# Overlap rework around the patch-layout round trip, the row stacking for the mixed 3×3 convolution, and the order of side work near the second norm

A Trainium2 kernel in raw Bass, reviewed for correctness before it was run.

## The reference

~~~python
import numpy as np
import jax
import jax.numpy as jnp
def _softmax(x, axis=-1):
    return jax.nn.softmax(x, axis=axis)
def _gelu(x):
    return jax.nn.gelu(x, approximate=True)
def _silu(x):
    return jax.nn.silu(x)
def _sigmoid(x):
    return jax.nn.sigmoid(x)
def _layernorm(x, axis=-1, eps=1e-05):
    m = jnp.mean(x, axis=axis, keepdims=True)
    v = jnp.var(x, axis=axis, keepdims=True)
    return (x - m) / jnp.sqrt(v + eps)
def _scatter_add(tgt, idx, src, axis=0):
    return tgt.at[idx].add(src)
def _segment_sum(src, seg, n):
    return jax.ops.segment_sum(src, seg, n)
kernel_name = 'mk_conv_preact_d4_conv_nchw64_r2_d1e8b8'
def setup_inputs(seed: int=0):
    np.random.seed(seed)
    _w = jnp.asarray
    def _rec_inputs():
        import jax
        import jax.numpy as jnp
        _gk = jax.random.key(seed)
        x = 7.22e-05 + 1 * jax.random.normal(jax.random.fold_in(_gk, 1), (32, 32, 32, 32), jnp.float32)
        return x
    x = _rec_inputs()
    def _L0_conv_setup():
        import jax, jax.numpy as jnp
        import numpy as np
        PS = 8
        E = 8
        def patchify(x, ps):
            B, C, h, w = x.shape
            nv, nh = (h // ps, w // ps)
            xp = jnp.pad(x, ((0, 0), (0, 0), (1, 1), (1, 1)))
            k = ps + 2
            iv = jnp.arange(nv)[:, None] * ps + jnp.arange(k)[None, :]
            ih = jnp.arange(nh)[:, None] * ps + jnp.arange(k)[None, :]
            win = xp[:, :, iv[:, None, :, None], ih[None, :, None, :]]
            return win.reshape(B * nv * nh, C, k, k)
        def unpatchify(y, h, w, ps):
            y = y[:, :, 1:-1, 1:-1]
            nv, nh = (h // ps, w // ps)
            C = y.shape[1]
            p = y.reshape(-1, C, nv * nh, ps * ps)
            B = p.shape[0]
            p = p.transpose(0, 1, 3, 2)
            p = p.reshape(B, C, ps, ps, nv, nh)
            p = p.transpose(0, 1, 4, 2, 5, 3)
            return p.reshape(B, C, h, w)
        key = jax.random.key(seed)
        k1, k2, k3 = jax.random.split(key, 3)
        C = 32
        x = jax.random.normal(k1, (32, C, 32, 32), dtype=jnp.float32)
        Wg = jax.random.normal(k2, (C, E), dtype=jnp.float32) * 0.05
        bg = jnp.zeros((E,), dtype=jnp.float32)
        Wexp = jax.random.normal(k3, (E, C, C, 3, 3), dtype=jnp.float32) * 0.05
        bexp = jnp.zeros((E, C), dtype=jnp.float32)
        return {'x': x, 'Wg': Wg, 'bg': bg, 'Wexp': Wexp, 'bexp': bexp}
    _L0_conv_all = _L0_conv_setup()
    _L0_conv_in = {k: v for k, v in _L0_conv_all.items() if k in ('Wg', 'bg', 'Wexp', 'bexp')}
    del _L0_conv_all
    def _L1_conv_setup():
        import jax, jax.numpy as jnp
        import numpy as np
        B, C_IN, H, W = (32, 32, 64, 64)
        C_OUT, E, K = (32, 4, 3)
        key = jax.random.key(seed)
        k1, k2, k3, k4 = jax.random.split(key, 4)
        x = jax.random.normal(k1, (B, C_IN, H, W), dtype=jnp.float32)
        w_route = jax.random.normal(k2, (E, C_IN), dtype=jnp.float32) * (1.0 / np.sqrt(C_IN))
        b_route = jax.random.normal(k3, (E,), dtype=jnp.float32) * 0.01
        fan_in = C_IN * K * K
        w_experts = jax.random.normal(k4, (E, C_OUT, C_IN, K, K), dtype=jnp.float32) * (1.0 / np.sqrt(fan_in))
        return {'x': x, 'w_route': w_route, 'b_route': b_route, 'w_experts': w_experts}
    _L1_conv_all = _L1_conv_setup()
    _L1_conv_in = {k: v for k, v in _L1_conv_all.items() if k in ('w_route', 'b_route', 'w_experts')}
    del _L1_conv_all
    def _L2_conv_setup():
        import jax, jax.numpy as jnp
        import numpy as np
        NUM_EMBEDDINGS = 512
        EMBEDDING_DIM = 32
        COMMITMENT_COST = 0.25
        key = jax.random.key(seed)
        k1, k2 = jax.random.split(key)
        B, D, H, W = (32, EMBEDDING_DIM, 32, 32)
        inputs = jax.random.normal(k1, (B, D, H, W), dtype=jnp.float32)
        lim = 1.0 / NUM_EMBEDDINGS
        codebook = jax.random.uniform(k2, (NUM_EMBEDDINGS, EMBEDDING_DIM), dtype=jnp.float32, minval=-lim, maxval=lim)
        return {'inputs': inputs, 'codebook': codebook}
    _L2_conv_all = _L2_conv_setup()
    _L2_conv_in = {k: v for k, v in _L2_conv_all.items() if k in ('codebook',)}
    del _L2_conv_all
    def _L3_conv_setup():
        import jax, jax.numpy as jnp
        import numpy as np
        K = 3
        def _bilinear_sample_one(img, px, py):
            C, H, W = img.shape
            x0 = jnp.floor(px)
            y0 = jnp.floor(py)
            x1 = x0 + 1.0
            y1 = y0 + 1.0
            wx1 = px - x0
            wx0 = 1.0 - wx1
            wy1 = py - y0
            wy0 = 1.0 - wy1
            def tap(xi, yi, w):
                valid = (xi >= 0) & (xi <= W - 1) & (yi >= 0) & (yi <= H - 1)
                xc = jnp.clip(xi, 0, W - 1).astype(jnp.int32)
                yc = jnp.clip(yi, 0, H - 1).astype(jnp.int32)
                v = img[:, yc, xc]
                return v * (w * valid)[None]
            return tap(x0, y0, wx0 * wy0) + tap(x1, y0, wx1 * wy0) + tap(x0, y1, wx0 * wy1) + tap(x1, y1, wx1 * wy1)
        key = jax.random.key(seed)
        k1, k2, k3 = jax.random.split(key, 3)
        N, C_in, C_out, H, W = (8, 32, 32, 64, 64)
        inputs = jax.random.normal(k1, (N, C_in, H, W), dtype=jnp.float32)
        w_grid = jax.random.normal(k2, (2 * K * K, C_in), dtype=jnp.float32) * 0.01
        b_grid = jnp.zeros((2 * K * K,), dtype=jnp.float32)
        w_conv = jax.random.normal(k3, (C_out, C_in, K, K), dtype=jnp.float32) / np.sqrt(C_in * K * K)
        return {'inputs': inputs, 'w_grid': w_grid, 'b_grid': b_grid, 'w_conv': w_conv}
    _L3_conv_all = _L3_conv_setup()
    _L3_conv_in = {k: v for k, v in _L3_conv_all.items() if k in ('w_grid', 'b_grid', 'w_conv')}
    del _L3_conv_all
    return {'x': x, 'L0_conv_Wg': _L0_conv_in['Wg'], 'L0_conv_bg': _L0_conv_in['bg'], 'L0_conv_Wexp': _L0_conv_in['Wexp'], 'L0_conv_bexp': _L0_conv_in['bexp'], 'L1_conv_w_route': _L1_conv_in['w_route'], 'L1_conv_b_route': _L1_conv_in['b_route'], 'L1_conv_w_experts': _L1_conv_in['w_experts'], 'L2_conv_codebook': _L2_conv_in['codebook'], 'L3_conv_w_grid': _L3_conv_in['w_grid'], 'L3_conv_b_grid': _L3_conv_in['b_grid'], 'L3_conv_w_conv': _L3_conv_in['w_conv']}
def reference(x, L0_conv_Wg, L0_conv_bg, L0_conv_Wexp, L0_conv_bexp, L1_conv_w_route, L1_conv_b_route, L1_conv_w_experts, L2_conv_codebook, L3_conv_w_grid, L3_conv_b_grid, L3_conv_w_conv):
    import jax
    import jax.numpy as jnp
    def _L0_conv_ref(x, Wg, bg, Wexp, bexp):
        import jax, jax.numpy as jnp
        import numpy as np
        PS = 8
        E = 8
        def patchify(x, ps):
            B, C, h, w = x.shape
            nv, nh = (h // ps, w // ps)
            xp = jnp.pad(x, ((0, 0), (0, 0), (1, 1), (1, 1)))
            k = ps + 2
            iv = jnp.arange(nv)[:, None] * ps + jnp.arange(k)[None, :]
            ih = jnp.arange(nh)[:, None] * ps + jnp.arange(k)[None, :]
            win = xp[:, :, iv[:, None, :, None], ih[None, :, None, :]]
            return win.reshape(B * nv * nh, C, k, k)
        def unpatchify(y, h, w, ps):
            y = y[:, :, 1:-1, 1:-1]
            nv, nh = (h // ps, w // ps)
            C = y.shape[1]
            p = y.reshape(-1, C, nv * nh, ps * ps)
            B = p.shape[0]
            p = p.transpose(0, 1, 3, 2)
            p = p.reshape(B, C, ps, ps, nv, nh)
            p = p.transpose(0, 1, 4, 2, 5, 3)
            return p.reshape(B, C, h, w)
        B, C, H, W = x.shape
        v_pad = PS - H % PS
        h_pad = PS - W % PS
        x = jnp.pad(x, ((0, 0), (0, 0), (0, v_pad), (0, h_pad)))
        h, w = (x.shape[2], x.shape[3])
        patched = patchify(x, PS)
        feat = patched.mean(axis=(2, 3))
        logits = feat @ Wg + bg
        probs = jax.nn.softmax(logits, axis=-1)
        routing = jax.nn.one_hot(jnp.argmax(logits, axis=-1), E, dtype=probs.dtype) * probs
        def expert(w_, b_):
            y = jax.lax.conv_general_dilated(patched, w_, (1, 1), 'SAME', dimension_numbers=('NCHW', 'OIHW', 'NCHW'))
            return jax.nn.relu(y + b_[None, :, None, None])
        outs = jax.vmap(expert)(Wexp, bexp)
        combined = jnp.einsum('ne,encij->ncij', routing, outs)
        y = unpatchify(combined, h, w, PS)
        return y[:, :, :H, :W]
    def _L1_conv_ref(x, w_route, b_route, w_experts):
        import jax, jax.numpy as jnp
        import numpy as np
        B, C_IN, H, W = (32, 32, 64, 64)
        C_OUT, E, K = (32, 4, 3)
        pooled = jnp.mean(x, axis=(2, 3))
        routing = jax.nn.sigmoid(pooled @ w_route.T + b_route)
        w_mixed = jnp.einsum('be,eoihw->boihw', routing, w_experts)
        def conv_one(xi, wi):
            return jax.lax.conv_general_dilated(xi[None], wi, window_strides=(1, 1), padding='SAME', dimension_numbers=('NCHW', 'OIHW', 'NCHW'))[0]
        y = jax.vmap(conv_one)(x, w_mixed)
        return y
    def _L2_conv_ref(inputs, codebook):
        import jax, jax.numpy as jnp
        import numpy as np
        NUM_EMBEDDINGS = 512
        EMBEDDING_DIM = 32
        COMMITMENT_COST = 0.25
        x = jnp.transpose(inputs, (0, 2, 3, 1))
        input_shape = x.shape
        flat = x.reshape(-1, EMBEDDING_DIM)
        distances = jnp.sum(flat * flat, axis=1, keepdims=True) + jnp.sum(codebook * codebook, axis=1) - 2.0 * flat @ codebook.T
        indices = jnp.argmin(distances, axis=1)
        quantized = codebook[indices].reshape(input_shape)
        quantized = x + jax.lax.stop_gradient(quantized - x)
        return jnp.transpose(quantized, (0, 3, 1, 2))
    def _L3_conv_ref(inputs, w_grid, b_grid, w_conv):
        import jax, jax.numpy as jnp
        import numpy as np
        K = 3
        def _bilinear_sample_one(img, px, py):
            C, H, W = img.shape
            x0 = jnp.floor(px)
            y0 = jnp.floor(py)
            x1 = x0 + 1.0
            y1 = y0 + 1.0
            wx1 = px - x0
            wx0 = 1.0 - wx1
            wy1 = py - y0
            wy0 = 1.0 - wy1
            def tap(xi, yi, w):
                valid = (xi >= 0) & (xi <= W - 1) & (yi >= 0) & (yi <= H - 1)
                xc = jnp.clip(xi, 0, W - 1).astype(jnp.int32)
                yc = jnp.clip(yi, 0, H - 1).astype(jnp.int32)
                v = img[:, yc, xc]
                return v * (w * valid)[None]
            return tap(x0, y0, wx0 * wy0) + tap(x1, y0, wx1 * wy0) + tap(x0, y1, wx0 * wy1) + tap(x1, y1, wx1 * wy1)
        N, C, H, W = inputs.shape
        k = K
        off = jnp.einsum('nchw,oc->nohw', inputs, w_grid) + b_grid[None, :, None, None]
        off = off.transpose(0, 2, 3, 1).reshape(N, H, W, k, k, 2)
        base_x = jnp.linspace(-1.0, 1.0, W)
        base_y = jnp.linspace(-1.0, 1.0, H)
        koff_x = jnp.linspace(-(k - 1) / (W - 1), (k - 1) / (W - 1), k)
        koff_y = jnp.linspace(-(k - 1) / (H - 1), (k - 1) / (H - 1), k)
        gx = base_x[None, None, :, None, None] + koff_x[None, None, None, None, :] + off[..., 0]
        gy = base_y[None, :, None, None, None] + koff_y[None, None, None, :, None] + off[..., 1]
        gx = gx.transpose(0, 1, 3, 2, 4).reshape(N, H * k, W * k)
        gy = gy.transpose(0, 1, 3, 2, 4).reshape(N, H * k, W * k)
        px = (gx + 1.0) * 0.5 * (W - 1)
        py = (gy + 1.0) * 0.5 * (H - 1)
        sampled = jax.vmap(_bilinear_sample_one)(inputs, px, py)
        out = jax.lax.conv_general_dilated(sampled, w_conv, window_strides=(k, k), padding='VALID', dimension_numbers=('NCHW', 'OIHW', 'NCHW'))
        return out
    def _gn(v, G=32, eps=1e-05):
        B_, C_, H_, W_ = v.shape
        g = v.reshape(B_, G, C_ // G, H_, W_)
        m = jnp.mean(g, axis=(2, 3, 4), keepdims=True)
        s = jnp.var(g, axis=(2, 3, 4), keepdims=True)
        return ((g - m) / jnp.sqrt(s + eps)).reshape(v.shape)
    def _ln_c(v, eps=1e-06):
        m = jnp.mean(v, axis=1, keepdims=True)
        s = jnp.var(v, axis=1, keepdims=True)
        return (v - m) / jnp.sqrt(s + eps)
    def _ln_t(v, eps=1e-05):
        m = jnp.mean(v, axis=-1, keepdims=True)
        s = jnp.var(v, axis=-1, keepdims=True)
        return (v - m) / jnp.sqrt(s + eps)
    def _to_tokens(v):
        B_, C_, H_, W_ = v.shape
        return v.reshape(B_, C_, H_ * W_).transpose(0, 2, 1)
    def _from_tokens(t, like):
        B_, C_, H_, W_ = like.shape
        return t.transpose(0, 2, 1).reshape(B_, C_, H_, W_)
    x = x + _L0_conv_ref(_gn(x), L0_conv_Wg, L0_conv_bg, L0_conv_Wexp, L0_conv_bexp)
    x = x + _L1_conv_ref(_gn(x), L1_conv_w_route, L1_conv_b_route, L1_conv_w_experts)
    x = x + _L2_conv_ref(_gn(x), L2_conv_codebook)
    x = x + _L3_conv_ref(_gn(x), L3_conv_w_grid, L3_conv_b_grid, L3_conv_w_conv)
    return x
_drawn_inputs = setup_inputs
def setup_inputs(seed=0):
    import zlib
    import numpy as np
    out = dict(_drawn_inputs(seed))
    spreads = {'L0_conv_bg': (0.0, 0.1), 'L0_conv_bexp': (0.0, 0.644), 'L3_conv_b_grid': (0.0, 0.1)}
    factors = {'L1_conv_w_route': 64.0, 'L1_conv_b_route': 8.0, 'L2_conv_codebook': 57.51}
    for name, (base, spread) in spreads.items():
        noise = np.random.default_rng([zlib.crc32(name.encode()), seed]).standard_normal(out[name].shape)
        drawn = base * np.exp(spread * noise) if base else spread * noise
        out[name] = jnp.asarray(drawn.astype(out[name].dtype))
    for name, factor in factors.items():
        out[name] = (out[name] * factor).astype(out[name].dtype)
    return out
~~~

## The kernel before

This version passed the check below.

Parts that the change does not touch are left out, as marked.

~~~python
from contextlib import ExitStack
import numpy as np
import concourse.bass as bass
from concourse import mybir
ALU = mybir.AluOpType
ACT = mybir.ActivationFunctionType
AX = mybir.AxisListType
F32 = mybir.dt.float32
U32 = mybir.dt.uint32
BF16 = mybir.dt.bfloat16
F16 = mybir.dt.float16
B, C, H, W = 32, 32, 32, 32
PIX = H * W
IMG = 4
GROUPS = B // IMG
P = IMG * C
PS = 8
NV = H // PS + 1
PATCHES = NV * NV
WIN = PS + 2
G0 = NV * PS + 2
WROW = WIN * WIN
CUT = PS * WIN
E0 = 8
ROWN = NV * PS * PS
E1 = 4
G1 = W + 2
TAPS = 9
BLK = 4
NBLK = W // BLK
XB = 4
KC = NBLK // XB
XW = BLK + 1
SET = IMG
HALVES = 2
HELD = 4
TURNED = 3
DENSE = 3
STRUNG = HALVES * DENSE
FETCHED = TAPS - STRUNG
TENTS = 3
SPREADS = 4
FETCHES = 3
SHIFT = 14
ZCUTS = 2
CORNERS = 4
TX = W + 2
TY = H + 1
FLATS = 4
EIGHTH = W // 4
CODES = 512
CCH = CODES // 128
TILES = PIX // 128
CHUNKS = TILES
TC = TAPS * C
PARTK = TC // 3
EPS = 1e-5
EXPERT = 3 * C * 3 * C
PICK = EXPERT // 2
ITEMS = PATCHES * IMG
SLICES = 3
XS = IMG * NV * CUT
SLICE = XS + IMG * NV * 3 * C
KEPT = 4
SLICED = 16 * (3 * IMG + 1)
GROUP_TILES = 32
SCORE_HALVES = 20
WHOLE = float(3 << 22)
FAR = 35.0
MIDDLE = FAR * (NBLK - 1) / 2 + (H + 1) / 2
PARTS = 3
INPUTS = ["x", "Wg", "bg", "Wexp", "bexp", "w_route", "b_route", "w_mix", "codebook", "codebook_t",
          "w_grid", "b_grid", "w_conv", "ident", "gate_of", "ones",
          "code_at", "first_rank", "grid", "row_at", "column_at"]
def build(nc, A):
    ctx = ExitStack()
    with ctx:
        def sb(name, shape, dt=F32):
            return ctx.enter_context(nc.sbuf_tensor(name, shape, dt))
        def bank(name):
            return ctx.enter_context(nc.psum_tensor(name, [128, 512], F32))
        def sem(name):
            return ctx.enter_context(nc.semaphore(name))
# ... lines 84 to 90 left out
        bg = sb("bg_sb", [ITEMS, E0])
        wmix = sb("wmix", [3 * C, E1, 3 * C])
        wroute = sb("wroute", [128, IMG, E1])
        broute = sb("broute", [128, E1])
        cb2 = sb("cb2", [128, CODES])
        negone = sb("negone", [C, 1])
# ... lines 97 to 113 left out
        w0 = [a[0:3 * C, XS:].rearrange("p (n i d o) -> p n i d o", i=IMG, d=3, o=C) for a in slices]
        win = arena[:, 0:PATCHES * WROW].rearrange("p (n s) -> p n s", s=WROW)
        pairs = sb("pairs", [128, IMG, EIGHTH, 2, C])
        zrow = arena[0:96, PICK:PICK + ZCUTS * 128].rearrange("p (m n) -> p m n", m=ZCUTS)
        raw = arena[:, 2 * SLICE:].rearrange("p (k i n) -> p k i n", k=KC, i=IMG)
        wsum = sb("wsum", [128, PATCHES])
        feat = sb("feat", [ITEMS, C])
        feat_t = sb("feat_t", [C, ITEMS])
# ... lines 122 to 124 left out
        first_expert = sb("first_expert", [IMG * NV, NV, 2], U32)
        rt_t = sb("rt_t", [2 * E0, PATCHES, IMG])
        gb = sb("gb", [128, 2, PATCHES])
        yc_sb = sb("yc", [128, NV * ROWN])
        yc = yc_sb[:]
        yb = arena[:, SLICE:SLICE + NV * ROWN]
        xp1 = sb("xp1", [128, G1 * G1])
        sm1 = sb("sm1", [128, 4, IMG, E1])
        mix = sb("mix", [3 * C, IMG, 3 * C])
        xn2_sb = sb("xn2", [128, PIX + W])
# ... lines 135 to 162 left out
        tent = sb("tent", [128, TENTS, KC, STRUNG, 128])
        xs1 = arena[0:3 * C, 2560:2560 + IMG * H * G1].rearrange("p (i n) -> p i n", i=IMG)
        picked = arena[0:ITEMS, 0:PICK]
        first_picked = [tent[:].rearrange("p u c d n -> p (u c d n)")[0:ITEMS, 0:PICK],
# ... lines 167 to 175 left out
        PO = PT[:, 384:512]
        PP = [P0, P1, P2, P3, P4]
        STRIPS = [P3, P5, P6]
        SCORES = [P0, P1]
        CELLS = [P2, P4]
        w_dram = nc.dram_tensor("picked_weights", [ITEMS, 2, PICK], F32).ap()
        win_dram = nc.dram_tensor("windows", [IMG, C * PATCHES, WROW], F32).ap()
        sum_dram = nc.dram_tensor("window_means", [IMG, C * PATCHES], F32).ap()
        y_dram = nc.dram_tensor("y_patches", [IMG, C * PATCHES, PS * PS], F32).ap()
        z_dram = [nc.dram_tensor(f"z_rows_{h}", [TILES * IMG, STRUNG * 128], F32).ap() for h in range(2)]
        pairs_dram = [nc.dram_tensor(f"row_pairs_{h}", [IMG * TY * TX, 2 * C], F32).ap() for h in range(2)]
# ... lines 187 to 200 left out
        first_named = sem("first_named")
        first_in = [sem(f"first_in{v}") for v in range(NV)]
        first_out = [sem(f"first_out{v}") for v in range(NV)]
        wsum_ready = sem("wsum_ready")
        wsum_out = sem("wsum_out")
        feat_loaded = sem("feat_loaded")
        feat_turned = sem("feat_turned")
        feat_sb = sem("feat_sb")
        logit_ready = sem("logit_ready")
        diff_ready = sem("diff_ready")
        exp_ready = sem("exp_ready")
        route_ready = sem("route_ready")
        route_t = sem("route_t")
        route_t_sb = sem("route_t_sb")
        gate_done = sem("gate_done")
        gate_ready = sem("gate_ready")
        conv0_done = sem("conv0_done")
        conv0_read = sem("conv0_read")
        yc_done = sem("yc_done")
        y_out = [sem(f"y_out{i}") for i in range(IMG)]
        y_in = sem("y_in")
        pooled = sem("pooled")
        xn1_ready = sem("xn1_ready")
        stacked = [sem(f"stacked{n}") for n in range(2)]
        rlog_ready = sem("rlog_ready")
        z_ready = sem("z_ready")
        ez_ready = sem("ez_ready")
        bd_ready = sem("bd_ready")
        conv1_done = sem("conv1_done")
        x2_ready = sem("x2_ready")
        xn2_ready = sem("xn2_ready")
        staged2 = sem("staged2")
        score_done = sem("score_done")
        score_read = sem("score_read")
        code_ready = sem("code_ready")
        diag_ready = sem("diag_ready")
        spelt_done = sem("spelt_done")
        spelt_sb = sem("spelt_sb")
        onehot_ready = sem("onehot_ready")
        q_done = sem("q_done")
        q_read = sem("q_read")
        xn3_ready = sem("xn3_ready")
        off_done = sem("off_done")
        cells_t = sem("cells_t")
        cells_sb = sem("cells_sb")
        rows_ready = sem("rows_ready")
        columns_ready = sem("columns_ready")
# ... lines 248 to 275 left out
        PLACE = {}
        reached = -SHIFT
        for name, many in (("row0", 5), ("row1", 5), ("row2", 5), ("row3", 5), ("y", 5), ("features", 1), ("pool", 4),
                           ("mix", 2), ("conv1", 1), ("norm2", 2), ("scores", SCORE_HALVES), ("spell", 1), ("pick", 1),
                           ("norm3", 2), ("rows", 2), ("near", 3)):
            PLACE[name] = (reached, reached + many)
# ... lines 282 to 286 left out
        ALL = GROUPS * GROUP_TILES
        LEFT = HALVES * (ALL - GROUP_TILES) - SHIFT
        ON_POOL = {"features": (0,), "pool": (0,), "mix": (0,), "conv1": (0,), "norm2": (0,)}
# ... lines 290 to 297 left out
        POOL_SUMS = [0]
# ... lines 299 to 307 left out
        MOST = (NV - 1) * NV
# ... lines 309 to 313 left out
        def _(sp):
# ... lines 315 to 330 left out
            def spread_rows(N):
# ... lines 332 to 339 left out
                sp.dma_start(zs[:, N % SPREADS, :],
                             bass.AP(src.tensor, src.offset + STRUNG * 128 * n, [[0, 128], [1, STRUNG * 128]])
                             ).then_inc(spread_in[N % SPREADS], 16)
            def load_picture(b):
# ... lines 344 to 349 left out
                for q in range(XB):
                    for k in range(KC):
                        x = BLK * (XB * k + q) + 1
                        sp.dma_start(raw[H * q:H * (q + 1), k],
                                     bass.AP(src.tensor, src.offset + 2 * C * (IMG * TX + x),
                                             [[IMG * TX * 2 * C, H], [TX * 2 * C, IMG], [1, XW * 2 * C]])
                                     ).then_inc(picture_loaded[q], 16)
            def pair_top(b):
                dst = pairs_dram[b % 2]
                for i in range(IMG):
                    sp.dma_start(bass.AP(dst.tensor, dst.offset + 2 * C * (TX * i + 1) + C,
                                         [[EIGHTH * 2 * C, 4], [2 * C, EIGHTH], [1, C]]),
                                 pairs[0:4, i, :, 0]).then_inc(top_out[b % 2], 16)
# ... lines 363 to 370 left out
                if n == 21:
                    store(b, 0)
            def features_out(k):
                sp.wait_ge(wsum_ready, k + 1)
                sp.dma_start(sum_dram.rearrange("i (c n) -> (i c) n", c=C), wsum[:]).then_inc(wsum_out, 16)
            def features_in(k):
                sp.wait_ge(wsum_out, 16 * (k + 1))
                sp.dma_start(feat[:], sum_dram.rearrange("i (n c) -> n i c", c=C)).then_inc(feat_loaded, 16)
            def windows(k):
                sp.wait_ge(win_ready, k + 1)
                if k > 0:
                    sp.wait_ge(sliced[0], SLICED * 2 * k)
                    sp.wait_ge(sliced[1], SLICED * 2 * k)
                    sp.wait_ge(sliced[2], SLICED * k)
                for i in range(IMG):
                    sp.dma_start(win_dram[i].rearrange("(c n) s -> c (n s)", c=C),
                                 win[C * i:C * (i + 1)].rearrange("p n s -> p (n s)")).then_inc(win_out[i], 16)
            def store_weights(k, h):
                sp.wait_ge(w_picked[h], 16 * k)
                sp.dma_start(w_dram[:, h, :], picked).then_inc(w_out, 16)
            def stack_rows(g):
                sp.wait_ge(xn1_ready, g + 1)
                for i in range(IMG):
                    for dy in range(3):
                        sp.dma_start(xs1[C * dy:C * (dy + 1), i], xp1[C * i:C * (i + 1), G1 * dy:G1 * (dy + H)]
                                     ).then_inc(stacked[i // 2], 16)
            def load_slice(k, v):
                if v >= SLICES:
                    sp.wait_ge(conv0_done, NV * k + v - SLICES + 1)
                elif v == 0:
                    for i in range(IMG):
                        sp.wait_ge(win_out[i], 16 * (k + 1))
                    if k > 0:
                        sp.wait_ge(w_out, 16 * 2 * k)
                        sp.wait_ge(conv0_done, NV * k - 1)
                elif v == 2 and k > 0:
                    sp.wait_ge(rows_out, 16 * k)
                s = v % SLICES
                for i in range(IMG):
                    a = win_dram[i].rearrange("(p c) s -> c p s", c=C)[:, NV * v:NV * (v + 1)]
                    for dy in range(3):
                        sp.dma_start(xs0[s][C * dy:C * (dy + 1), i], a[:, :, dy * WIN:dy * WIN + CUT]
                                     ).then_inc(sliced[s], 16)
                if k > 0:
                    sp.dma_start(w0[s].rearrange("p n i d o -> p (n i) (d o)"),
                                 w_dram[IMG * NV * v:IMG * NV * (v + 1)].rearrange("n h (p w) -> (h p) n w", w=3 * C)
                                 ).then_inc(sliced[s], 16)
            def front(g):
                k = g + 1 if g + 1 < GROUPS else None
                def at(name, first=0, end=None):
                    for J in halves_at(g, name, first, end):
                        half(J)
                full = MOST * C // PATCHES
                def y_out_rows(part, rows, n0, n1):
                    sp.wait_ge(yc_done, NV * g + rows)
                    if part == 0 and g > 0:
                        sp.wait_ge(y_in, 16 * 2 * IMG * g)
                    for i in range(IMG):
                        sp.dma_start(y_dram[i].rearrange("(p c) s -> c p s", c=C)[:, n0:n1],
                                     yc[C * i:C * (i + 1), PS * PS * n0:PS * PS * n1].rearrange(
                                         "c (p s) -> c p s", s=PS * PS)).then_inc(y_out[i], 16)
                def y_in_rows(part, c0, c1):
                    for i in range(IMG):
                        sp.wait_ge(y_out[i], 16 * (2 * g + part + 1))
                        sp.dma_start(yb[C * i + c0:C * i + c1, :],
                                     y_dram[i].rearrange("(c n) s -> c (n s)", c=C)[c0:c1]).then_inc(y_in, 16)
                at("row0", 0, 3)
                if g > 0:
                    load_slice(g, 2)
                at("row0", 3)
                load_slice(g, SLICES)
                for v in range(1, NV - 1):
                    at(f"row{v}")
                    if v + SLICES < NV:
                        load_slice(g, v + SLICES)
                    if v == 2 and k:
                        features_out(k)
                y_out_rows(0, NV - 1, 0, MOST)
                if k:
                    features_in(k)
                y_in_rows(0, 0, full)
                y_out_rows(1, NV, MOST, PATCHES)
                at("y", 0, 2)
                y_in_rows(1, full, C)
                at("y", 2)
                if k:
                    windows(k)
                at("features")
                stack_rows(g)
                at("pool")
                at("mix")
                at("conv1")
                at("norm2")
                for t in range(TILES):
                    at("scores", beside_score(t, 0)[0], beside_score(t, IMG - 1)[1])
                    if t == 2 and k:
                        store_weights(k, 0)
                    if t == 6 and k:
                        store_weights(k, 1)
                at("spell")
                at("pick")
                if k:
                    load_slice(k, 0)
                at("norm3")
                if k:
# ... lines 476 to 497 left out
        def _(pool):
            pool.wait_ge(zeroed, 1)
            for i in range(IMG):
                r = slice(C * i, C * (i + 1))
                pool.dma_start(wroute[r, i, :], A["w_route"]).then_inc(loaded_later, 16)
            pool.dma_start(wmix[:], A["w_mix"]).then_inc(loaded_later, 16)
            pool.dma_start(broute[:], A["b_route"].partition_broadcast(128)).then_inc(loaded_later, 16)
            pool.dma_start(cb2[0:C, :], A["codebook_t"]).then_inc(loaded_later, 16)
# ... lines 506 to 510 left out
            def pick_weights(k, h):
# ... lines 512 to 521 left out
                pool.indirect_dma_start(picked, None, A["Wexp"],
                                        bass.IndirectOffsetOnAxis(ap=expert[:, h:h + 1], axis=0)).then_inc(w_picked[h], 16)
            def pick_first(v):
                n = slice(IMG * NV * v, IMG * NV * (v + 1))
# ... lines 526 to 529 left out
                for h in range(2):
                    at = expert[0:IMG * NV, h:h + 1] if v == 0 else first_expert[:, v, h:h + 1]
                    pool.indirect_dma_start(first_picked[h][n], None, A["Wexp"],
                                            bass.IndirectOffsetOnAxis(ap=at, axis=0)).then_inc(first_in[v], 16)
            grid0 = xp0[:].rearrange("p (h w) -> p h w", w=G0)
            def clear_edges(h):
                dst = pairs_dram[h]
                for x in (0, TX - 1):
                    pool.dma_start(bass.AP(dst.tensor, dst.offset + 2 * C * x,
                                           [[IMG * TX * 2 * C, TY], [TX * 2 * C, IMG], [1, 2 * C]]),
                                   fetched[0:TY, 0].rearrange("p k q c -> p (k q c)")[:, 0:IMG * 2 * C].rearrange(
                                       "p (i n) -> p i n", i=IMG)).then_inc(edges_out[h], 16)
                for y, a in ((0, 0), (TY - 1, 1)):
                    pool.dma_start(bass.AP(dst.tensor, dst.offset + 2 * C * (IMG * TX * y + 1) + C * a,
                                           [[2 * C, W], [TX * 2 * C, IMG], [1, C]]),
                                   fetched[0:W, 0].rearrange("p k q c -> p (k q c)")[:, 0:IMG * C].rearrange(
                                       "p (i n) -> p i n", i=IMG)).then_inc(edges_out[h], 16)
            def fetch(N, k):
# ... lines 548 to 561 left out
                pool.indirect_dma_start(fetched[:, N % FETCHES, k].rearrange("p q c -> p (q c)"), None,
                                        pairs_dram[b % 2],
                                        bass.IndirectOffsetOnAxis(ap=corner[:, b % 2, at:at + 1], axis=0)
                                        ).then_inc(fetched_in[N % FETCHES], 16)
            def windows(k):
# ... lines 567 to 572 left out
                for v in range(NV):
                    a = grid0[:, PS * v:PS * v + WIN, :]
                    m = pool.tensor_copy(win[:, NV * v:NV * (v + 1), :].rearrange("p n (r q) -> p n r q", q=WIN),
                                         bass.AP(a.tensor, a.offset, [a.ap[0], [PS, NV], [G0, WIN], [1, WIN]]))
                m.then_inc(win_ready, 1)
            def subtract(g):
# ... lines 579 to 613 left out
            for g in range(GROUPS):
# ... lines 615 to 623 left out
                at("y", 2)
                for name in ("features", "pool", "mix", "conv1", "norm2"):
                    at(name)
                if k:
# ... lines 628 to 643 left out
        def _(act):
# ... lines 645 to 708 left out
                    act.wait_ge(conv0_done, v - SLICES + 1)
                act.wait_ge(first_out[v], 16 * 2)
                act.dma_start(w0[s].rearrange("p n i d o -> p (n i) (d o)"),
                              w_dram[IMG * NV * v:IMG * NV * (v + 1)].rearrange("n h (p w) -> (h p) n w", w=3 * C)
                              ).then_inc(sliced[s], 16)
            def route(k):
                act.wait_ge(diff_ready, k + 1)
                act.activation(lg[:, 2], lg[:, 1], ACT.Exp).then_inc(exp_ready, 1)
            def front(g):
                k = g + 1 if g + 1 < GROUPS else None
                def at(name, first=0, end=None):
                    for J in halves_at(g, name, first, end):
                        half(J)
                if k and k >= KEPT:
                    load_x(k)
                at("row0", 0, 3)
                if k:
                    root(k, 0)
                at("row0", 3)
                for v in range(1, NV - 1):
                    at(f"row{v}")
                at("y")
                at("features")
                root(g, 1)
                at("pool", 0, 3)
                act.wait_ge(z_ready, g + 1)
                act.activation(sm1[:, 2], sm1[:, 1], ACT.Exp, scale=-1.0).then_inc(ez_ready, 1)
                at("pool", 3)
                at("mix")
                if k:
                    route(k)
                at("conv1")
                root(g, 2)
                act.wait_ge(xn2_ready, g + 1)
                def stage(t, i):
                    n = IMG * (TILES * g + t) + i
                    if n >= IMG:
                        act.wait_ge(score_done, n - IMG + 1)
                    act.copy(xs2[2 * C * (i % 2):2 * C * (i % 2) + C, i // 2, :], xn2[C * i:C * (i + 1), 128 * t:128 * (t + 1)]).then_inc(staged2, 1)
                def spell(t):
                    act.wait_ge(code_ready, TILES * g + t + 1)
                    if TILES * g + t > 0:
                        act.wait_ge(spelt_done, TILES * g + t)
                    for i in range(IMG):
                        m = act.activation(diag[:, i, :], ident_h[:], ACT.Copy, scale=code_f[:, t % 2, i:i + 1])
                    m.then_inc(diag_ready, 1)
                def copy_spelt(t):
                    act.wait_ge(spelt_done, TILES * g + t + 1)
                    if TILES * g + t > 0:
                        act.wait_ge(onehot_ready, TILES * g + t)
                    act.copy(spelt[:], P2[:, :]).then_inc(spelt_sb, 1)
                for i in range(IMG):
                    stage(0, i)
                at("norm2")
                for t in range(TILES):
                    for i in range(IMG):
                        if t < TILES - 1:
                            stage(t + 1, i)
                        at("scores", *beside_score(t, i))
                        if i == 0 and t > 0:
                            spell(t - 1)
                        if i == 1 and t > 0:
                            copy_spelt(t - 1)
                spell(TILES - 1)
                at("spell")
                copy_spelt(TILES - 1)
                at("pick")
                root(g, 3)
                at("norm3")
                if g > 0:
                    act.wait_ge(pairs_out[(g - 1) % 2], 16 * 4 * ((g - 1) // 2 + 1))
                    act.wait_ge(top_out[(g - 1) % 2], 16 * 4 * ((g - 1) // 2 + 1))
                for m in range(FLATS):
                    act.wait_ge(cells_t, FLATS * g + m + 1)
                    n = slice(4 * (m % 2), 4 * (m % 2) + 4)
                    act.copy(pairs[:, :, n, m // 2], CELLS[m % 2][:, :].rearrange("p (n i c) -> p i n c", n=4, i=IMG)
                             ).then_inc(cells_sb, 1)
# ... lines 786 to 791 left out
                for r in range(4):
                    act.dma_start(bass.AP(dst.tensor, dst.offset + 2 * C * (IMG * TX + EIGHTH * r + 1),
                                          [[IMG * TX * 2 * C, H], [TX * 2 * C, IMG], [1, EIGHTH * 2 * C]]),
                                  pairs[r:128:4].rearrange("p i n y c -> p i (n y c)")).then_inc(pairs_out[g % 2], 16)
# ... lines 796 to 835 left out
        def _(dve):
# ... lines 837 to 866 left out
            def prepare():
                for t in (xp1[:], xs2[:], cb2[C:2 * C, :], cb2[2 * C:, :], xn2_sb[:, PIX:]):
                    dve.memset(t, 0.0)
                dve.drain()
# ... lines 871 to 958 left out
            def features(k):
                dve.drain()
                a = xp0[:]
                dve.tensor_reduce(rowsum, bass.AP(a.tensor, a.offset, [a.ap[0], [G0, G0], [PS, NV], [1, WIN]]),
                                  AX.X, ALU.add)
                dve.drain()
                a = rowsum
                dve.tensor_reduce(wsum[:].rearrange("p (v h) -> p v h", h=NV),
                                  bass.AP(a.tensor, a.offset, [a.ap[0], [PS * NV, NV], [1, NV], [NV, WIN]]),
                                  AX.X, ALU.add)
                dve.drain()
# ... lines 970 to 973 left out
            def route(k):
# ... lines 975 to 994 left out
                dve.tensor_scalar(lg[:, 4], lg[:, 3], mx[:, 1:2], None, ALU.is_equal)
            def gates(k):
                dve.wait_ge(exp_ready, k + 1)
                dve.tensor_reduce(mx[:, 2:3], lg[:, 2], AX.X, ALU.add)
# ... lines 999 to 1005 left out
            def copy_gates(k):
                dve.wait_ge(gate_done, k + 1)
                dve.tensor_copy(gb[:].rearrange("p a n -> p (a n)"), P4[:, 384:384 + 2 * PATCHES]).then_inc(gate_ready, 1)
            def front(g):
                k = g + 1 if g + 1 < GROUPS else None
# ... lines 1011 to 1043 left out
                dve.drain()
                grid1 = xp1[:].rearrange("p (h w) -> p h w", w=G1)[:, 1:H + 1, 1:W + 1]
                if g > 0:
                    dve.wait_ge(conv1_done, 2 * g)
# ... lines 1048 to 1059 left out
                dve.wait_ge(rlog_ready, g + 1)
                dve.tensor_tensor(sm1[:, 1], P0[:, 0:IMG * E1].rearrange("p (i e) -> p i e", e=E1),
                                  broute[:].unsqueeze(1).broadcast_to([128, IMG, E1]), ALU.add).then_inc(z_ready, 1)
                at("pool", 3, 4)
                dve.wait_ge(ez_ready, g + 1)
                dve.tensor_scalar(sm1[:, 2], sm1[:, 2], 1.0, None, ALU.add)
                dve.drain()
                dve.reciprocal(sm1[:, 0], sm1[:, 2])
                dve.drain()
                for e in range(E1):
                    for i in range(IMG):
                        share = sm1[0:3 * C, 0, i, e:e + 1]
                        if e == 0:
                            dve.tensor_scalar(mix[:, i], wmix[:, e, :], share, None, ALU.mult)
                        else:
                            m = dve.scalar_tensor_tensor(out=mix[:, i], in0=wmix[:, e, :], scalar=share, in1=mix[:, i],
                                                         op0=ALU.mult, op1=ALU.add)
                    if e == 1:
                        at("pool", 4)
                    dve.drain()
                m.then_inc(bd_ready, 1)
                at("mix")
                if k:
                    route(k)
                def second_residual(h):
                    dve.wait_ge(conv1_done, 2 * g + h + 1)
                    x = xres[:, 512 * h:512 * (h + 1)]
                    dve.tensor_tensor(x, x, PP[1 + h][:, :], ALU.add).then_inc(x2_ready, 1)
                second_residual(0)
                if k:
                    gates(k)
                at("conv1")
                dve.drain()
                stat(xres, 0)
                second_residual(1)
                dve.drain()
                if g > 0:
                    dve.wait_ge(cells_t, FLATS * g)
                norm(g, 2, xres, xn2).then_inc(xn2_ready, 1)
                at("norm2")
                def unit(t, i):
                    n = IMG * (TILES * g + t) + i
                    dve.wait_ge(score_done, n + 1)
                    dve.max(top[:, i, :], SCORES[n % 2][:, :])
                    dve.drain()
                    dve.max_index(code[:, i, :], top[:, i, :], SCORES[n % 2][:, :]).then_inc(score_read, 1)
                def compare(t):
                    dve.wait_ge(spelt_sb, TILES * g + t + 1)
                    if TILES * g + t > 0:
                        dve.wait_ge(q_done, TILES * g + t)
                    for c in range(CCH):
                        m = dve.tensor_scalar(onehot[:, c, :], spelt[:], code_at[:, c:c + 1], None, ALU.is_equal)
                    m.then_inc(onehot_ready, 1)
                def residual(h):
                    c = slice(512 * h, 512 * (h + 1))
                    dve.wait_ge(q_done, TILES * g + 4 * (h + 1))
                    dve.tensor_tensor(q2[:, c], P4[:, :], xn2[:, c], ALU.subtract).then_inc(q_read, 1)
                    dve.drain()
                    dve.tensor_tensor(q2[:, c], q2[:, c], xn2[:, c], ALU.add)
                    dve.drain()
                    dve.tensor_tensor(xres[:, c], xres[:, c], q2[:, c], ALU.add)
                    dve.drain()
                for t in range(TILES):
# ... lines 1123 to 1186 left out
            route(0)
            gates(0)
            copy_route(0)
            copy_gates(0)
# ... lines 1191 to 1195 left out
            add_x(GROUPS - 1, 1)
        @engines.tensor
        def _(pe):
            def convolve(k):
# ... lines 1200 to 1256 left out
            def spread_gates(k):
                pe.wait_ge(route_t_sb, k + 1)
                for a in range(2):
                    for i in range(IMG):
                        m = pe.matmul(P4[C * i:C * (i + 1), 384 + PATCHES * a:384 + PATCHES * (a + 1)], spread[:, a, :],
                                      rt_t[:, :, i], start=True, stop=True)
                m.then_inc(gate_done, 1)
            def front(g):
# ... lines 1265 to 1268 left out
                def conv(v):
                    s = v % SLICES
                    pe.wait_ge(sliced[s], SLICED * ((g if s == 2 else 2 * g + v // SLICES) + 1))
                    if v < 2 and g > 0:
                        pe.wait_ge(rows_sb, g)
                    if NV * g + v >= 2:
                        pe.wait_ge(conv0_read, NV * g + v - 1)
                    for n in range(NV):
                        for dx in range(3):
                            for i in range(IMG):
                                a = xs0[s][:, i, n, dx:CUT]
                                a = bass.AP(a.tensor, a.offset, [a.ap[0], [WIN, PS], [1, PS]])
                                m = pe.matmul(PP[v % 2][C * i:C * (i + 1), PS * PS * n:PS * PS * (n + 1)],
                                              w0[s][:, n, i, dx, :], a, start=(dx == 0), stop=(dx == 2))
                    m.then_inc(conv0_done, 1)
                for v in range(NV - 1):
                    conv(v)
                    at(f"row{v}")
                conv(NV - 1)
                at("y")
                if k:
                    features(k)
                at("features")
                if k:
                    weigh_features(k)
                at("pool")
                pe.wait_ge(pooled, g + 1)
                pe.matmul(P0[:, 0:IMG * E1], ones[:], sm1[:, 3].rearrange("p i e -> p (i e)"), start=True, stop=True).then_inc(rlog_ready, 1)
                at("mix")
                pe.wait_ge(bd_ready, g + 1)
                for n in range(2):
                    pe.wait_ge(stacked[n], 16 * 6 * (g + 1))
                if g > 0:
                    pe.wait_ge(cells_sb, FLATS * g)
                grid1 = xs1.rearrange("p i (h w) -> p i h w", w=G1)
                for h in range(2):
                    for dx in range(3):
                        for i in range(IMG):
                            m = pe.matmul(PP[1 + h][C * i:C * (i + 1), :], mix[:, i, C * dx:C * (dx + 1)],
                                          grid1[:, i, H // 2 * h:H // 2 * (h + 1), dx:dx + W],
                                          start=(dx == 0), stop=(dx == 2))
                    m.then_inc(conv1_done, 1)
                    if h == 0:
                        at("conv1")
                at("norm2")
                pe.wait_ge(x2_ready, 2 * (g + 1))
                def scores(t, i):
                    n = IMG * (TILES * g + t) + i
                    pe.wait_ge(staged2, n + 1)
                    if n >= 2:
                        pe.wait_ge(score_read, n - 1)
                    half = slice(2 * C * (i % 2), 2 * C * (i % 2 + 1))
                    pe.matmul(SCORES[n % 2][:, :], xs2[half, i // 2, :], cb2[half, :], start=True, stop=True
                              ).then_inc(score_done, 1)
                def spell(t):
                    pe.wait_ge(diag_ready, TILES * g + t + 1)
                    if TILES * g + t > 0:
                        pe.wait_ge(spelt_sb, TILES * g + t)
                    pe.matmul(P2[:, :], ones_h[:], diag[:].rearrange("p i n -> p (i n)"), start=True, stop=True
                              ).then_inc(spelt_done, 1)
                def pick_code(t):
                    pe.wait_ge(onehot_ready, TILES * g + t + 1)
                    if t == 0 and k:
                        pe.wait_ge(gate_ready, k + 1)
                    if t % 4 == 0 and 2 * g + t // 4 > 0:
                        pe.wait_ge(q_read, 2 * g + t // 4)
                    for c in range(CCH):
# ... lines 1336 to 1396 left out
LOADS = 16 * (11 + IMG)
LOADS_LATER = 16 * (IMG + 5 + 3)
def constants():
# ... lines 1400 to 1411 left out
    return {
        "ident": np.eye(128, dtype=f),
        "gate_of": gate,
        "ones": np.ones((128, 128), f),
        "code_at": np.arange(CODES, dtype=f).reshape(CCH, 128).T,
        "first_rank": np.tile(np.arange(E0, 0, -1, dtype=f), (ITEMS, 1)),
        "grid": grid.reshape(128, 2, TILES * TAPS),
        "row_at": np.stack([MIDDLE - (np.arange(128, dtype=f) % H + 1) - FAR * (XB * c + np.arange(128) // H)
                            for c in range(KC)], 1).astype(f),
        "column_at": np.arange(1, XW + 1, dtype=f),
    }
def kernel(**inputs):
    import concourse.bacc as bacc
    from concourse.bass_utils import run_bass_kernel_spmd
    a = {k: np.asarray(v) for k, v in inputs.items()}
    arrays = {
        "x": a["x"].reshape(B * C, PIX),
        "Wg": a["L0_conv_Wg"],
        "bg": a["L0_conv_bg"],
        "Wexp": a["L0_conv_Wexp"].transpose(0, 3, 2, 4, 1).reshape(2 * E0, PICK),
        "bexp": a["L0_conv_bexp"],
        "w_route": a["L1_conv_w_route"].T,
        "b_route": a["L1_conv_b_route"],
        "w_mix": a["L1_conv_w_experts"].transpose(3, 2, 0, 4, 1).reshape(3 * C, E1, 3 * C),
        "codebook": a["L2_conv_codebook"],
        "codebook_t": a["L2_conv_codebook"].T,
        "w_grid": a["L3_conv_w_grid"].T,
        "b_grid": a["L3_conv_b_grid"],
        "w_conv": a["L3_conv_w_conv"].transpose(2, 3, 1, 0).reshape(TC, C),
    }
    arrays.update(constants())
    arrays = {f"in_{k}": np.ascontiguousarray(v) for k, v in arrays.items()}
    nc = bacc.Bacc("TRN2", target_bir_lowering=False, num_devices=1)
    aps = {k: nc.dram_tensor(f"in_{k}", arrays[f"in_{k}"].shape, mybir.dt.from_np(arrays[f"in_{k}"].dtype),
                             kind="ExternalInput").ap() for k in INPUTS}
    aps["out"] = nc.dram_tensor("out", (B * C, PIX), F32, kind="ExternalOutput").ap()
    build(nc, aps)
    r = run_bass_kernel_spmd(nc, [arrays], core_ids=[0])
    return r.results[0]["out"].reshape(B, C, H, W)
~~~

## The change

The change shortens the path from the first convolution's patches to the scores. Row stacking takes one DMA per image instead of three, giving a channel-major row order, and the mixed expert weights are laid out to match. The second part of the patch store is issued before the first part is loaded back, so the two directions overlap. Side work of the "pool" and "conv1" places moves off the critical chain: the router matmul, the second residual half and the norm come earlier, and `gates` and most of the moved filler halves come later.

~~~diff
--- before.py
+++ after.py
@@ -220,9 +220,9 @@
         y_out = [sem(f"y_out{i}") for i in range(IMG)]
         y_in = sem("y_in")
         pooled = sem("pooled")
         xn1_ready = sem("xn1_ready")
-        stacked = [sem(f"stacked{n}") for n in range(2)]
+        stacked = sem("stacked")
         rlog_ready = sem("rlog_ready")
         z_ready = sem("z_ready")
         ez_ready = sem("ez_ready")
         bd_ready = sem("bd_ready")
@@ -390,11 +390,11 @@
                 sp.dma_start(w_dram[:, h, :], picked).then_inc(w_out, 16)
             def stack_rows(g):
                 sp.wait_ge(xn1_ready, g + 1)
                 for i in range(IMG):
-                    for dy in range(3):
-                        sp.dma_start(xs1[C * dy:C * (dy + 1), i], xp1[C * i:C * (i + 1), G1 * dy:G1 * (dy + H)]
-                                     ).then_inc(stacked[i // 2], 16)
+                    a = xp1[C * i:C * (i + 1), :]
+                    sp.dma_start(xs1[:, i], bass.AP(a.tensor, a.offset, [a.ap[0], [G1, 3], [1, G1 * H]])
+                                 ).then_inc(stacked, 16)
             def load_slice(k, v):
                 if v >= SLICES:
                     sp.wait_ge(conv0_done, NV * k + v - SLICES + 1)
                 elif v == 0:
@@ -447,10 +447,10 @@
                         features_out(k)
                 y_out_rows(0, NV - 1, 0, MOST)
                 if k:
                     features_in(k)
+                y_out_rows(1, NV, MOST, PATCHES)
                 y_in_rows(0, 0, full)
-                y_out_rows(1, NV, MOST, PATCHES)
                 at("y", 0, 2)
                 y_in_rows(1, full, C)
                 at("y", 2)
                 if k:
@@ -728,17 +728,17 @@
                 for v in range(1, NV - 1):
                     at(f"row{v}")
                 at("y")
                 at("features")
+                at("pool", 0, 1)
                 root(g, 1)
-                at("pool", 0, 3)
+                at("pool", 1, 3)
                 act.wait_ge(z_ready, g + 1)
                 act.activation(sm1[:, 2], sm1[:, 1], ACT.Exp, scale=-1.0).then_inc(ez_ready, 1)
                 at("pool", 3)
                 at("mix")
                 if k:
                     route(k)
-                at("conv1")
                 root(g, 2)
                 act.wait_ge(xn2_ready, g + 1)
                 def stage(t, i):
                     n = IMG * (TILES * g + t) + i
@@ -758,8 +758,9 @@
                         act.wait_ge(onehot_ready, TILES * g + t)
                     act.copy(spelt[:], P2[:, :]).then_inc(spelt_sb, 1)
                 for i in range(IMG):
                     stage(0, i)
+                at("conv1")
                 at("norm2")
                 for t in range(TILES):
                     for i in range(IMG):
                         if t < TILES - 1:
@@ -1085,18 +1086,18 @@
                     dve.wait_ge(conv1_done, 2 * g + h + 1)
                     x = xres[:, 512 * h:512 * (h + 1)]
                     dve.tensor_tensor(x, x, PP[1 + h][:, :], ALU.add).then_inc(x2_ready, 1)
                 second_residual(0)
+                dve.drain()
+                stat(xres, 0)
+                second_residual(1)
+                dve.drain()
+                if g > 0:
+                    dve.wait_ge(cells_t, FLATS * g)
+                norm(g, 2, xres, xn2).then_inc(xn2_ready, 1)
                 if k:
                     gates(k)
                 at("conv1")
-                dve.drain()
-                stat(xres, 0)
-                second_residual(1)
-                dve.drain()
-                if g > 0:
-                    dve.wait_ge(cells_t, FLATS * g)
-                norm(g, 2, xres, xn2).then_inc(xn2_ready, 1)
                 at("norm2")
                 def unit(t, i):
                     n = IMG * (TILES * g + t) + i
                     dve.wait_ge(score_done, n + 1)
@@ -1290,15 +1291,15 @@
                     features(k)
                 at("features")
                 if k:
                     weigh_features(k)
-                at("pool")
+                at("pool", 0, 2)
                 pe.wait_ge(pooled, g + 1)
                 pe.matmul(P0[:, 0:IMG * E1], ones[:], sm1[:, 3].rearrange("p i e -> p (i e)"), start=True, stop=True).then_inc(rlog_ready, 1)
+                at("pool", 2)
                 at("mix")
                 pe.wait_ge(bd_ready, g + 1)
-                for n in range(2):
-                    pe.wait_ge(stacked[n], 16 * 6 * (g + 1))
+                pe.wait_ge(stacked, 16 * IMG * (g + 1))
                 if g > 0:
                     pe.wait_ge(cells_sb, FLATS * g)
                 grid1 = xs1.rearrange("p i (h w) -> p i h w", w=G1)
                 for h in range(2):
@@ -1307,10 +1308,9 @@
                             m = pe.matmul(PP[1 + h][C * i:C * (i + 1), :], mix[:, i, C * dx:C * (dx + 1)],
                                           grid1[:, i, H // 2 * h:H // 2 * (h + 1), dx:dx + W],
                                           start=(dx == 0), stop=(dx == 2))
                     m.then_inc(conv1_done, 1)
-                    if h == 0:
-                        at("conv1")
+                at("conv1")
                 at("norm2")
                 pe.wait_ge(x2_ready, 2 * (g + 1))
                 def scores(t, i):
                     n = IMG * (TILES * g + t) + i
@@ -1431,9 +1431,9 @@
         "Wexp": a["L0_conv_Wexp"].transpose(0, 3, 2, 4, 1).reshape(2 * E0, PICK),
         "bexp": a["L0_conv_bexp"],
         "w_route": a["L1_conv_w_route"].T,
         "b_route": a["L1_conv_b_route"],
-        "w_mix": a["L1_conv_w_experts"].transpose(3, 2, 0, 4, 1).reshape(3 * C, E1, 3 * C),
+        "w_mix": a["L1_conv_w_experts"].transpose(2, 3, 0, 4, 1).reshape(3 * C, E1, 3 * C),
         "codebook": a["L2_conv_codebook"],
         "codebook_t": a["L2_conv_codebook"].T,
         "w_grid": a["L3_conv_w_grid"].T,
         "b_grid": a["L3_conv_b_grid"],
~~~

## The check

The check is the build for the chip, then a run in the instruction-level simulator with its race detector on. The run must end, and the outputs must be finite and agree with the reference within bounds. The ways it can end:

A. it passes
B. a data race: two accesses to the same memory (SBUF, PSUM or DRAM) that nothing orders, a PSUM bank conflict among them
C. a semaphore race: a wait that different increments can meet, or an increment or clear that is not ordered with a wait and can change what the wait sees
D. deadlock or hang: instructions wait on each other for ever, whether the build finds the cycle, the simulator stops, or the run times out
E. NaN or inf turns up in an output or on the way
F. wrong values: finite, but they differ from the reference by more than the check allows
G. a read of memory that was never written or still holds another tile's data, or an access out of bounds
H. the build refuses the kernel: no space, an operand or instruction that the hardware rules do not allow, or a check of the builder such as low-precision accumulation
I. the chip stops the program with an error

## The review, before the run

**Row stacking.** The source is `[a.ap[0], [G1, 3], [1, G1 * H]]`. It walks channel, then dy, then 1088 elements, so row `3*c + dy` of `xs1[:, i]` receives `xp1[c, 34*dy + ...]`. The last element is 2·34 + 1088 − 1 = 1155, inside the 1156 columns of `xp1`.

The weights move from `(3, 2, 0, 4, 1)` to `(2, 3, 0, 4, 1)`, which gives row `3*cin + ky`. Both matmul operands therefore agree, and only the summation order changes. `share` comes from an all-ones matmul, so it is the same in every partition.

The shapes [96, 1088] and [32, 3, 1088] differ, but the passing kernel already fills `feat` [100, 32] from a [25, 4, 32] pattern. The destination names each element once, and a source may overlap.

**`stacked`.** Four DMAs add 64 per group, and the PE waits for `16 * IMG * (g + 1)`, the full total. The next group's stacking needs `xn1_ready`. The DVE reaches that only after `dve.wait_ge(conv1_done, 2 * g)`, so no later increment can fill this wait. Safe.

**conv1, residual and norm.** The PE now issues both halves into P1 and P2 before `at("conv1")`. The DVE consumes both under `conv1_done` before its own `at("conv1")`. `root(g, 2)` on ACT runs within the DVE's norm, and `route(k)` precedes `root(g, 2)`, so the later `gates(k)` still gets `exp_ready`. Scores into P0 and P1 still wait for `x2_ready` at `2 * (g + 1)`. Drains remain around `stat` and before `norm`.

**Router matmul.** It now runs between the second and third "pool" halves on the PE. If the DVE put its third half before `pooled` and needed the PE's third half, this could hang. Those DVE lines are not shown. The old order already ran PE half 3 before the router matmul, while DVE and ACT half 3 came after it, so the PE does not need their same-numbered halves. A small risk remains.

**Patch round trip, the least trusted place.** The old order was `y_out_rows(0, ...)`, `y_in_rows(0, ...)`, `y_out_rows(1, ...)`. SP waited for `y_out[i]` at `16 * (2 * g + part + 1)` before it issued the second store on that semaphore, so only one DMA per semaphore was in flight.

The new order issues `y_out_rows(1, NV, MOST, PATCHES)` first. For g = 0 and image 0:

- The first store adds 16 to `y_out[0]`, and the second adds another 16.
- Nothing makes the second store wait for the first. Its only wait is `yc_done`, which tells of compute and not of the first store landing.
- `y_in_rows(0, 0, full)` then waits for 16, while up to 32 can arrive.

The Trainium skill's page "DMA: Bandwidth & Descriptors" says that a DMA's engines each post their own +1, that DMAs from one issuing engine need not complete in order, and that two in-flight DMAs on one semaphore can satisfy a wait early. Fifteen increments from the first store and one from the second make 16. The load of channels 0–24 then reads `y_dram` rows 0–624 while part of rows 0–639 is still being written. The threshold sits between two unordered sets of increments, in every group and for all four images.

The addresses of the second store (rows 640–799) do not meet the first load, and `y_in_rows(1, full, C)` waits for the full `16 * (2 * g + 2)`. The fault is only in the first wait. The kernel elsewhere gives in-flight DMAs of different rows or slots separate semaphores (`first_in[v]`, `spread_in[N % SPREADS]`, `fetched_in[...]`). That suits a detector that objects to a threshold between two unordered sets of increments. The fault appears at g = 0, before most other risks can show.

A semaphore per part, or the old order, would close it.

Chances: A 12%, B 8%, C 70%, D 4%, E 0%, F 2%, G 1%, H 3%, I 0%.

Forecast: C

## The result

The version failed with a semaphore race.

~~~text
SemaphoreRace: SP (I-158) waits for semaphore $150 y_out0 >= 16, which can be met by SP (I-146) (incremented it to 16) and also by SP (I-153) (incremented it to 32): on hardware the wait may pass after either.
~~~

## The repair

A later version passed the same check. Against the failing version:

~~~diff
--- before.py
+++ after.py
@@ -211,19 +211,19 @@
         exp_ready = sem("exp_ready")
         route_ready = sem("route_ready")
         route_t = sem("route_t")
         route_t_sb = sem("route_t_sb")
         gate_done = sem("gate_done")
         gate_ready = sem("gate_ready")
         conv0_done = sem("conv0_done")
         conv0_read = sem("conv0_read")
         yc_done = sem("yc_done")
-        y_out = [sem(f"y_out{i}") for i in range(IMG)]
+        y_out = [[sem(f"y_out{part}{i}") for i in range(IMG)] for part in range(2)]
         y_in = sem("y_in")
         pooled = sem("pooled")
         xn1_ready = sem("xn1_ready")
         stacked = sem("stacked")
         rlog_ready = sem("rlog_ready")
         z_ready = sem("z_ready")
         ez_ready = sem("ez_ready")
         bd_ready = sem("bd_ready")
         conv1_done = sem("conv1_done")
@@ -422,22 +422,22 @@
                         half(J)
                 full = MOST * C // PATCHES
                 def y_out_rows(part, rows, n0, n1):
                     sp.wait_ge(yc_done, NV * g + rows)
                     if part == 0 and g > 0:
                         sp.wait_ge(y_in, 16 * 2 * IMG * g)
                     for i in range(IMG):
                         sp.dma_start(y_dram[i].rearrange("(p c) s -> c p s", c=C)[:, n0:n1],
                                      yc[C * i:C * (i + 1), PS * PS * n0:PS * PS * n1].rearrange(
-                                         "c (p s) -> c p s", s=PS * PS)).then_inc(y_out[i], 16)
+                                         "c (p s) -> c p s", s=PS * PS)).then_inc(y_out[part][i], 16)
                 def y_in_rows(part, c0, c1):
                     for i in range(IMG):
-                        sp.wait_ge(y_out[i], 16 * (2 * g + part + 1))
+                        sp.wait_ge(y_out[part][i], 16 * (g + 1))
                         sp.dma_start(yb[C * i + c0:C * i + c1, :],
                                      y_dram[i].rearrange("(c n) s -> c (n s)", c=C)[c0:c1]).then_inc(y_in, 16)
                 at("row0", 0, 3)
                 if g > 0:
                     load_slice(g, 2)
                 at("row0", 3)
                 load_slice(g, SLICES)
                 for v in range(1, NV - 1):
                     at(f"row{v}")
~~~

## Why

**The cause.** The change swaps two lines in `front(g)` on SP:

- Before: `y_out_rows(0, NV - 1, 0, MOST)`, `y_in_rows(0, 0, full)`, `y_out_rows(1, NV, MOST, PATCHES)`.
- After: `y_out_rows(0, ...)`, `y_out_rows(1, NV, MOST, PATCHES)`, `y_in_rows(0, 0, full)`.

Both stores still signal the same semaphore per image, `.then_inc(y_out[i], 16)`. The load still waits with `sp.wait_ge(y_out[i], 16 * (2 * g + part + 1))`.

**How the message arises.** The values place the event in group 0, because only the first two increments of `y_out[0]` can bring it to 16 and then to 32.

1. `y_out_rows(0, ...)` issues the first store of image 0, which brings `y_out0` to 16 when it completes. The tool names it I-146.
2. `y_out_rows(1, ...)` issues the second store of image 0, worth another 16. The tool names it I-153. Its only wait is `sp.wait_ge(yc_done, NV * g + rows)`, which tells that the results have been computed. With `k` set, `features_in(k)` lies between the stores, and its wait is on `wsum_out`. Neither wait tells that the first store has landed.
3. `y_in_rows(0, ...)` waits for 16 * (2·0 + 0 + 1) = 16. The tool names it I-158.

With both stores in flight, up to 32 can arrive, and 16 no longer identifies the first store. The message says as much: the wait "can be met by SP (I-146) (incremented it to 16) and also by SP (I-153) (incremented it to 32)".

**What the wait should guard.** The load reads channels 0 to 24 of `y_dram[i]`, 25 rows each, which is rows 0 to 624. The first store writes 20 patches of 32 channels, rows 0 to 639. An early pass would let the load read rows still being written.

**Why the old order was clean.** SP met the wait for part 0 of every image before it issued any part-1 store. Each semaphore then had only one store in flight.

By the code, the same overlap holds for images 1 to 3 and for later groups. There the wait is 16 * (2g + 1), while increments up to 16 * (2g + 2) can be in flight. The message names one case, so those are not shown.

**The repair.** Its three edits work together:

- The declaration makes one semaphore per part and image.
- Each store increments `y_out[part][i]`.
- Each load waits for `16 * (g + 1)` on its own part's semaphore.

Each semaphore now gets one increment per group. The next group's part-0 store waits for `y_in` at `16 * 2 * IMG * g`. That total needs all eight loads of each earlier group, and each load was issued after its own `y_out` wait. No later increment can therefore fill an earlier wait.

The second load also reads rows 625 to 639, which the first store wrote. SP has already met the part-0 wait for every image by then, so that order holds too.

This cures the fault and keeps the two stores overlapped. The repair contains no unrelated lines.

**What else the result settles.** The repaired version keeps the rest of the change and passes. The stacking DMA, the weight layout, the moved router matmul and the norm order are therefore not at fault under this check. How often the early pass would give wrong data is not settled.

## On a chip

It could do harm. The skill page "DMA: Bandwidth & Descriptors" says that a DMA's engines post their increments separately and that two DMAs in flight on one semaphore can satisfy a wait before the first has landed, with stale reads observed on trn2 in another program. Whether the gap between these two stores is short enough for that here was not run.

## The review in hindsight

The review was right. The step that decided it was to ask what the second store waits for after the swap: "Its only wait is `yc_done`, which tells of compute and not of the first store landing." From there it counted 16 awaited against 32 possible on `y_out[0]` at g = 0, which are the numbers in the tool's message.

It separated this from a data race between the second store and the first load by working out the row ranges. It also saw that the second load's wait, at the full total, was sound. The first fix it proposed, "A semaphore per part", is the one that was made.

Its doubt about a hang at the moved router matmul did not come true, since the repaired version keeps that order and passes. The argument given there shows that the PE does not need the other engines' same-numbered halves. It does not show that the DVE can do without the PE's, which was the hang named, and the review rightly left that as a small risk.

## What to carry to other kernels

When DMA stores are moved ahead of a wait, list for each semaphore every increment that can be in flight when that wait runs. A wait for part of the total names no particular DMA unless something makes the later ones wait until the counted ones have landed or the wait is met. Either give each DMA in flight its own semaphore, or wait for the full total of what has been issued, and in both cases check that no later increment on that semaphore can be issued before the counted ones have landed or the wait is met. A wait on compute, such as `yc_done`, does not by itself say whether an earlier store has landed.
